# A change to a kernel

A Trainium2 kernel in raw Bass. Each change is traced through the code before it is run; then its result is given, and at the end why.

## The inputs

From the reference program:

~~~python
kernel_name = 'mk_gnn_resnorm_d1_gnn_r8_608c05'
~~~

The reference program's inputs, by name, type and shape:

~~~text
x: float32 [6250, 256]
src: int32 [200000]
dst: int32 [200000]
L0_gnn_W_gc: float32 [256, 256]
L0_gnn_b_gc: float32 [256]
L0_gnn_W_res: float32 [256, 256]
L0_gnn_b_res: float32 [256]
L0_gnn_Wg: float32 [256, 64]
L0_gnn_bg: float32 [64]
L0_gnn_w1: float32 [64, 256, 512]
L0_gnn_b1: float32 [64, 512]
L0_gnn_w2: float32 [64, 512, 256]
L0_gnn_b2: float32 [64, 256]
L0_gnn_gamma: float32 [256]
L0_gnn_beta: float32 [256]
~~~

## The kernel

This version passes the check below. Parts that the changes do not touch are left out, as marked.

~~~python
import concourse.bass as bass
from concourse import mybir
from contextlib import ExitStack
F32 = mybir.dt.float32
BF16 = mybir.dt.bfloat16
I32 = mybir.dt.int32
U32 = mybir.dt.uint32
I16 = mybir.dt.int16
ALU = mybir.AluOpType
ACT = mybir.ActivationFunctionType
AX = mybir.AxisListType
P = 128
N, D, EDGES = 6250, 256, 200000
H, EX, TOPK, CAP = 512, 64, 2, 1024
BN_EPS = LN_EPS = 1e-5
NT = -(-N // P)
LAST = N - (NT - 1) * P
NPAD = NT * P
EB = -(-EDGES // (P * P))
EFULL = EDGES // P
ETAIL = EDGES - EFULL * P
CPG = 8
COLS = EB * P
GCOLS = COLS // CPG
RING = 6
HOTS = 2
GROUPS = -(-EDGES // (P * CPG))
STEPS = -(-GROUPS // RING)
LASTQ = GROUPS - (STEPS - 1) * RING
HB = 32
HQ = 2
HSTEPS = -(-(-(-EDGES // P)) // (HQ * HB))
SLOTCH = CAP // P
SC = EX * SLOTCH
MAIN = 3
TG = 7
NB = NT // TG
PAD_SRC = NPAD - 1
PAD_DST = 50 * P
UNUSED = 1.0e6
POOL_SCALES = tuple(range(2, NB))
DVE_NORMS = 4
DK, HK = D // P, H // P
def graph_moe_kernel(nc, x, src, dst, W_gc, b_gc, W_res, b_res, Wg, bg, w1, b1, w2, b2, gamma, beta, out):
    ctx = ExitStack()
    with ctx:
        def sb(name, shape, dt=F32):
            return ctx.enter_context(nc.sbuf_tensor(name, shape, dt))
        def sem(name):
            return ctx.enter_context(nc.semaphore(name))
        table = nc.dram_tensor("table", (NPAD, D), F32, kind="Internal").ap()
        nodes = nc.dram_tensor("nodes", (NPAD, D), F32, kind="Internal").ap()
        y2 = nc.dram_tensor("y2", (TOPK * NPAD, D), F32, kind="Internal").ap()
        xs = sb("xs", [P, NT, D])
        acc = sb("acc", [P, NT, D + 1])
        ident = sb("ident", [P, P])
        ones = sb("ones", [P, P])
        ones_last = sb("ones_last", [P, P])
        pcol = sb("pcol", [P, 1])
        iota_f = sb("iota_f", [P, P])
        iota_b = sb("iota_b", [P, P], BF16)
# ... lines 62 to 69 left out
        acc_flat = acc[:, :, :].rearrange("p t d -> p (t d)")
        raw_src = acc_flat[:, 0:COLS].bitcast(I32).rearrange("p (b e) -> p b e", e=P)
        raw_dst = acc_flat[:, COLS:2 * COLS].bitcast(I32).rearrange("p (b e) -> p b e", e=P)
        loT = acc_flat[:, 2 * COLS:2 * COLS + COLS // 2].bitcast(BF16)
        hiT = acc_flat[:, 2 * COLS + COLS // 2:3 * COLS].bitcast(BF16)
        srcT = sb("srcT", [P, COLS])
        dstT = sb("dstT", [P, COLS])
        high0 = RING // 2 * CPG * (D + 1)
        stage = sb("stage", [P, high0 + CPG * P])
        ring_low = sb("ring", [P, RING // 2, CPG, D + 1])
        ring_high = stage[:, 0:high0].rearrange("p (q j r) -> p q j r", q=RING // 2, j=CPG)
        ring_idx = sb("ring_idx", [P, RING, CPG], I32)
        hot_low = sb("hot", [P, CPG, P])
        hot = (hot_low[:, :, :], stage[:, high0:high0 + CPG * P].rearrange("p (j d) -> p j d", j=CPG))
        slots = sb("slots", [P, 2, SC], I32)
        hotx = slots[:, :, :].rearrange("p a s -> p (a s)").bitcast(F32).rearrange("p (j d) -> p j d", j=CPG)
        dstx = sb("dstx", [P, CPG])
        dstq = sb("dstq", [P, HOTS, CPG])
        neg_tile = sb("neg_tile", [P, NT])
        neg_base = sb("neg_base", [P, GCOLS])
        mnmx = sb("mnmx", [P, 2, EB])
        rng_f = sb("rng_f", [EB, 2, P // CPG])
        rng_i = sb("rng_i", [EB, 2, P // CPG], I32)
        rng = sb("rng", [1, 2, GCOLS])
        code = sb("code", [1, GCOLS], I32)
        deg = sb("deg", [P, NT])
        rs = sb("rs", [P, NT])
# ... lines 97 to 138 left out
        def piece(n):
            taken_to[0] += n
            return arena[:, taken_to[0] - n:taken_to[0]]
# ... lines 142 to 151 left out
        mean, var, vroot, scale = xS, yS, tS[:, 0:DK, :].rearrange("p c r -> p (c r)"), tS[:, DK:2 * DK, :].rearrange("p c r -> p (c r)")
        slot_idx = sb("slot_idx", [P, 2, 2, MAIN], I32)
        xtra_idx = sb("xtra_idx", [P, 2], I32)
        stats = srcT[:, 0:TG * 6].rearrange("p (t s) -> p t s", s=6)
        mv = srcT[:, TG * 6:TG * 6 + 2 * NT].rearrange("p (t s) -> p t s", s=2)
        banks = [ctx.enter_context(nc.psum_tensor(f"bank{i}", [P, 512], F32)) for i in range(8)]
        lo_hot = stage[:, 0:HQ * HB * P // 2].bitcast(BF16).rearrange("p (b n c) -> p b n c", b=HQ, c=HB)
        hi0 = HQ * HB * P // 2
        hi_hot = stage[:, hi0:hi0 + HQ * HB * NT // 2].bitcast(BF16).rearrange("p (b t c) -> p b t c", b=HQ, c=HB)
        ring_flat = ring_low[:, :, :, :].rearrange("p a b c -> p (a b c)")
        iota_n = ring_flat[:, 0:P * HB // 2].bitcast(BF16).rearrange("p (n c) -> p n c", c=HB)
        s0 = 2 * TG * D
        SFX = 656
        sfx = stage[0:1, s0:s0 + 2 * SFX].rearrange("o (a g) -> o a g", a=2)
        code_f = stage[0:1, s0 + 2 * SFX:s0 + 2 * SFX + GCOLS]
        sfx_one = code[:, :].bitcast(F32)
        scaled = stage[:, 0:2 * TG * D].rearrange("p (b t d) -> p b t d", b=2, t=TG)
        ini = sem("ini")
        const_p = sem("const_p")
        const_d = sem("const_d")
        src_loaded, dst_loaded, x_loaded, w_loaded = sem("src_loaded"), sem("dst_loaded"), sem("x_loaded"), sem("w_loaded")
        srch_f, dst_f = sem("srch_f"), sem("dst_f")
        tr_done, tr_copied = sem("tr_done"), sem("tr_copied")
        hots_ready, hist_mm = sem("hots_ready"), sem("hist_mm")
        mm_tr, mm_red, mm_row, nb_done = sem("mm_tr"), sem("mm_red"), sem("mm_row"), sem("nb_done")
        deg_ready, deg_sqrt, rs_ready = sem("deg_ready"), sem("deg_sqrt"), sem("rs_ready")
        h_ready = sem("h_ready")
        table_buf = [sem("table_buf0"), sem("table_buf1")]
        acc_zero = sem("acc_zero")
        code_ready = sem("code_ready")
        idx_ready = sem("idx_ready")
# ... lines 183 to 215 left out
        def nth(e, par):
            return e // 2 if isinstance(e, int) else (e - par) // 2
        def landed(e, par):
            return nth(e, par) * 16 + 16
        def prior_scatter(e, par):
            return nth(e, par) * 16
        def out_bank(k):
            return banks[6 + k % 2][:, 0:D]
        def ring(q):
            return ring_low[:, q, :, :] if q < RING // 2 else ring_high[:, q - RING // 2, :, :]
        block = ctx.enter_context(nc.Block())
        T_BANKS = (4, 5, 6, 7)
        NTR = -(-EB // 4)
        LISTS = 3
        def group_code(eng, g):
            return eng.value_load(code[0:1, bass.ds(g, 1)], min_val=0, max_val=(1 << 24) - 1)
        def field(eng, c, k):
            return nc.s_assert_within(eng.snap((c >> (6 * k)) & 63), 0, NT if k > 1 else NT - 1,
                                      skip_runtime_bounds_check_because="the tables hold tiles below NT")
        def a_tile(t):
            return nc.s_assert_within(t, 0, NT - 1, skip_runtime_bounds_check_because="the codes hold tiles below NT")
        DEPTH = 3
        def ticks_of_group(eng, c, tick):
            before = field(eng, c, 2)
            now = field(eng, c, 3)
            with eng.If(now > before):
                i = a_tile(before)
                def behind(k, stage):
                    with eng.If(i > k - 1):
                        stage(nc.s_assert_within(i - k, 0, NT - 1 - k,
                                                 skip_runtime_bounds_check_because="the branch holds it above zero"))
                tick(i, behind)
# ... lines 248 to 252 left out
                    def behind(k, stage):
                        with eng.If(t > k - 1):
                            stage(nc.s_assert_within(t - k, 0, NT - 1 - k,
                                                     skip_runtime_bounds_check_because="the branch holds it above zero"))
                    tick(t, behind)
            for t in range(NT, NT + DEPTH):
                def behind(k, stage):
                    if t - k < NT:
                        stage(t - k)
                tick(None, behind)
        def inv_sqrt(dve, r, s, d):
            dve.reciprocal(r, s)
            dve.drain()
            dve.tensor_tensor(s, r, r, ALU.mult)
            dve.drain()
            dve.tensor_tensor(s, s, d, ALU.mult)
            dve.drain()
            dve.tensor_scalar(s, s, -0.5, 1.5, ALU.mult, ALU.add)
            dve.drain()
            dve.tensor_tensor(r, r, s, ALU.mult)
        @block.sync
        def _(sp):
            sp.wait_ge(ini, 1)
            for raw, edges, loaded in ((raw_src, src, src_loaded), (raw_dst, dst, dst_loaded)):
# ... lines 277 to 279 left out
                sp.dma_start(raw[0:r, nb, :], edges[nb * P * P:EFULL * P].rearrange("(r e) -> r e", e=P)).then_inc(loaded, 16)
                sp.dma_start(raw[r:r + 1, nb, 0:ETAIL], edges[EFULL * P:EDGES].rearrange("(r e) -> r e", r=1)).then_inc(loaded, 16)
            sp.dma_start(xs[:, 0:NT - 1, :], x[0:(NT - 1) * P, :].rearrange("(t p) d -> p t d", p=P)).then_inc(x_loaded, 16)
            sp.dma_start(xs[0:LAST, NT - 1, :], x[(NT - 1) * P:N, :]).then_inc(x_loaded, 16)
            sp.dma_start(wgc[:, :, :], W_gc.rearrange("(k p) n -> p k n", p=P)).then_inc(w_loaded, 16)
            sp.dma_start(wres[:, :, :], W_res.rearrange("(k p) n -> p k n", p=P)).then_inc(w_loaded, 16)
# ... lines 286 to 290 left out
            y2v = y2.rearrange("(p r) d -> p (r d)", p=P)
            with sp.Fori(0, TOPK * NPAD // P // 2) as i:
                sp.dma_start(y2v[:, bass.ds(i * (2 * D), 2 * D)], zeros[:, :]).then_inc(y2_zeroed, 16)
            sp.wait_ge(mm_red, 1)
            sp.dma_start(rng[0:1, 0, :], rng_f[:, 0, :]).then_inc(mm_row, 16)
            sp.dma_start(rng[0:1, 1, :], rng_f[:, 1, :]).then_inc(mm_row, 16)
            for g in range(NB):
                sp.wait_ge(h_ready, g + 1)
                tv = table[g * TG * P:(g + 1) * TG * P, :].rearrange("(t p) r -> p t r", p=P)
                sp.dma_start(tv, scaled[:, g % 2, :, :]).then_inc(table_buf[g % 2], 16)
            def weights(e, par, first):
                if not first:
                    for k in range(MAIN):
                        sp.wait_ge(l1_done[k], e - 1)
                sp.dma_start(w1s[:, par, :, :], w1[bass.ds(e, 1), :, :].rearrange("o (k p) h -> p (o k) h", p=P)).then_inc(w1_in[par], 16)
                if not first:
                    for k in range(MAIN):
                        sp.wait_ge(l2_done[k], e - 1)
                    sp.wait_ge(out_ready, MAIN * e - MAIN)
                sp.dma_start(w2s[:, par, :, :], w2[bass.ds(e, 1), :, :].rearrange("o (j p) d -> p (o j) d", p=P)).then_inc(w2_in[par], 16)
                sp.dma_start(b2s[:, par, :], b2[bass.ds(e, 1), :].rearrange("o d -> (o d)").partition_broadcast(P)).then_inc(b2_in[par], 16)
# ... lines 312 to 340 left out
            sp.dma_start(out[(NT - 1) * P:N, :], acc[0:LAST, NT - 1, 0:D]).then_inc(stored, 16)
            sp.wait_ge(stored, 16 * (NB + 1))
        @block.gpsimd
        def _(pool):
            pool.iota(iota_f[:, :], pattern=[[1, P]], base=0, channel_multiplier=0,
                      allow_small_or_imprecise_dtypes=True).then_inc(const_p, 1)
            pool.iota(iota_b[:, :], pattern=[[1, P]], base=0, channel_multiplier=0,
                      allow_small_or_imprecise_dtypes=True).then_inc(const_p, 1)
            pool.iota(pcol[:, :], pattern=[[0, 1]], base=0, channel_multiplier=1,
                      allow_small_or_imprecise_dtypes=True).then_inc(const_p, 1)
            pool.iota(iota_s[:, :], pattern=[[1, SC]], base=0, channel_multiplier=0,
                      allow_small_or_imprecise_dtypes=True).then_inc(const_p, 1)
            pool.iota(neg_tile[:, :], pattern=[[-P, NT]], base=0, channel_multiplier=0,
                      allow_small_or_imprecise_dtypes=True).then_inc(const_p, 1)
            pool.iota(hnum[:, :, :], pattern=[[NT, TOPK], [1, NT]], base=1, channel_multiplier=0,
                      allow_small_or_imprecise_dtypes=True).then_inc(const_p, 1)
            pool.memset(acc_flat[:, 3 * COLS:], 0.0).then_inc(acc_zero, 1)
            pool.iota(iota_n, pattern=[[1, P], [0, HB]], base=0, channel_multiplier=0,
                      allow_small_or_imprecise_dtypes=True).then_inc(const_p, 1)
            pool.wait_ge(rs_ready, 1)
            pool.memset(ring_low[:, :, :, D:D + 1], 1.0).then_inc(const_p, 1)
            pool.memset(acc_flat[:, 0:3 * COLS], 0.0).then_inc(acc_zero, 1)
            pool.wait_ge(const_p, 8)
            node_reg, row_reg = pool.alloc_register("last_node"), pool.alloc_register("last_row")
            pool.reg_mov(node_reg, N - 1)
            pool.reg_mov(row_reg, TOPK * NPAD - 1)
            last_node, last_row = node_reg, row_reg
            def start():
                pool.sem_inc(pool_starts, 1)
            for q in range(2):
                pool.wait_ge(table_buf[q], 16 * ((NB + 1 - q) // 2))
            def gather(it, first, final=False):
                for q in range(LASTQ if final else RING):
                    if first and q == RING // 2:
                        pool.wait_ge(code_ready, 1)
                        pool.memset(ring_high[:, :, :, D:D + 1], 1.0).then_inc(high_ones, 1)
                    pool.wait_ge(idx_ready, it * RING + (q + 1))
                    if not first:
                        pool.wait_ge(acc_added, it * RING + (q - RING + 1))
                    start()
                    for j in range(CPG):
                        pool.indirect_dma_start(
                            out=ring(q)[:, j, 0:D], out_offset=None, in_=table[:, :],
                            in_offset=bass.IndirectOffsetOnAxis(ap=ring_idx[:, q, j:j + 1], axis=0),
                            bounds_check=last_node, oob_is_err=False).then_inc(gath[q], 16)
# ... lines 386 to 396 left out
            def load_slots(e, par, first):
                if not first:
                    pool.wait_ge(tokens_t, e - 1)
                    start()
                pool.tensor_copy(slot_idx[:, par, 0, :], gidx[:, bass.ds(e * SLOTCH, MAIN)]).then_inc(slot_copied, 1)
                pool.wait_ge(slot_copied, e + 1)
                start()
                for k in range(MAIN):
                    pool.indirect_dma_start(
                        out=xg[:, par, k, :], out_offset=None, in_=nodes[:, :],
                        in_offset=bass.IndirectOffsetOnAxis(ap=slot_idx[:, par, 0, k:k + 1], axis=0),
                        bounds_check=last_node, oob_is_err=False).then_inc(gathered[par][k], 16)
# ... lines 409 to 448 left out
            def chunks_of(e):
                return pool.value_load(nch_i[0:1, bass.ds(e, 1)], min_val=1, max_val=SLOTCH)
            def expert(e, par, first, ahead=True):
                extra_chunks(e, chunks_of(e))
                if ahead:
                    load_slots(e + 2, par, False)
                store_slots(e, par, first)
# ... lines 456 to 471 left out
            for g in POOL_SCALES:
                yv = acc[:, g * TG:(g + 1) * TG, 0:D]
                pool.tensor_tensor(yv, yv, scale[:, :].unsqueeze(1).to_broadcast([P, TG, D]), ALU.mult).then_inc(pool_scaled, 1)
        @block.scalar
        def _(act):
            n = 0
            for which in range(LISTS):
                target = (loT, hiT, dstT)[which]
                for c in range(NTR):
# ... lines 481 to 483 left out
                    n += 1
            act.wait_ge(deg_ready, 1)
            act.activation(tmp[:, :], deg[:, :], ACT.Sqrt).then_inc(deg_sqrt, 1)
            act.sem_inc(nd_stored, 16)
            act.sem_inc(nd_yst, 1)
            act.wait_ge(b1_t, 1)
            act.activation(b1T[:, :, :], banks[3][:, 0:HK * EX], ACT.Copy)
            act.drain()
            act.wait_ge(code_ready, 1)
            def indices(it, q, first):
                if not first:
                    act.wait_ge(gath[q], it * (16 * CPG))
                act.activation(ring_idx[:, q, :], srcT[:, bass.ds((it * RING + q) * CPG, CPG)], ACT.Copy).then_inc(idx_ready, 1)
            def tick(i, behind):
                if i is not None:
                    act.wait_ge(nd_deg, i + 1)
                    act.activation(mS[:, :], acc[:, bass.ds(i, 1), 0:D], ACT.Copy)
                    act.activation(xS[:, :], xs[:, bass.ds(i, 1), :], ACT.Copy).then_inc(nd_in, 1)
                    act.activation(tmp[:, bass.ds(i, 1)], deg[:, bass.ds(i, 1)], ACT.Sqrt).then_inc(nd_sqrt, 1)
                def transposed_y(t):
                    act.wait_ge(nd_ytr, t + 1)
                    act.activation(ytS[:, :, :], banks[5][:, 0:D], ACT.Copy).then_inc(nd_yt, 1)
# ... lines 506 to 509 left out
                def keep_y(t):
                    act.wait_ge(nd_y, t + 1)
                    act.dma_start(nodes[bass.ds(t * P, P), :], yS[:, :]).then_inc(nd_stored, 16)
                    act.activation(acc[:, bass.ds(t, 1), 0:D], yS[:, :], ACT.Copy).then_inc(nd_yst, 1)
                behind(1, keep_y)
                if i is not None:
# ... lines 516 to 522 left out
                    act.drain()
                    act.activation(r, s, ACT.Identity, scale=r).then_inc(nd_root, 1)
            LEAD = RING
            for q in range(LEAD):
                indices(0, q, True)
            def step(it, first):
                for q in range(RING):
                    ahead = q + LEAD
                    indices(it + ahead // RING, ahead % RING, first and ahead < RING)
                    ticks_of_group(act, group_code(act, it * RING + q), tick)
# ... lines 533 to 557 left out
                def hidden(k):
                    for j in range(HK):
                        last = act.activation(h1[:, k, j, :], banks[2 + k][:, j * P:(j + 1) * P], ACT.Gelu,
                                              bias=b1e[:, j:j + 1])
                    last.then_inc(h1_ready[k], 1)
# ... lines 563 to 584 left out
            def normalise(g):
                act.wait_ge(roots_ready, g + 1)
                for t in range(TG if g < NB - 1 else TG - DVE_NORMS):
                    tile = g * TG + t
                    last = act.activation(acc[:, tile, 0:D], acc[:, tile, 0:D], ACT.Identity, bias=deg[:, tile:tile + 1],
                                          scale=rs[:, tile:tile + 1])
                last.then_inc(normed, 1)
            for g in range(NB):
                act.wait_ge(lnvar_ready, g + 1)
                act.activation(tmp[:, g * TG:(g + 1) * TG], deg[:, g * TG:(g + 1) * TG], ACT.Sqrt).then_inc(lnvar_sqrt, 1)
                if g:
                    normalise(g - 1)
            normalise(NB - 1)
        @block.vector
        def _(dve):
# ... lines 600 to 607 left out
            dve.memset(valid[:, :], 1.0)
            dve.wait_ge(const_p, 6)
            dve.tensor_scalar(ident[:, :], iota_f[:, :], pcol[:, 0:1], None, ALU.is_equal)
            dve.tensor_scalar(tri[:, :], iota_f[:, :], pcol[:, 0:1], None, ALU.is_gt)
            dve.drain()
            dve.tensor_scalar(valid[:, NT - 1:NT], pcol[:, :], float(LAST), None, ALU.is_lt)
            dve.drain()
# ... lines 615 to 617 left out
            dve.wait_ge(src_loaded, 48)
            s_lo, s_hi = stage[:, 0:COLS].bitcast(I32), stage[:, COLS:2 * COLS].bitcast(I32)
            flat = raw_src[:, :, :].rearrange("p b e -> p (b e)")
            dve.tensor_scalar(s_lo, flat, P - 1, None, ALU.bitwise_and)
            dve.drain()
            dve.tensor_copy(stage[:, 2 * COLS:3 * COLS], s_lo).then_inc(srch_f, 1)
            dve.tensor_scalar(s_hi, flat, 7, None, ALU.arith_shift_right)
            dve.drain()
            dve.tensor_copy(stage[:, 3 * COLS:4 * COLS], s_hi).then_inc(srch_f, 1)
            dve.wait_ge(dst_loaded, 48)
            dstf = srcT[:, :]
            dve.tensor_copy(dstf, raw_dst[:, :, :].rearrange("p b e -> p (b e)")).then_inc(dst_f, 1)
            dve.drain()
            dv = dstf.rearrange("p (b e) -> p b e", e=P)
            dve.tensor_reduce(mnmx[:, 0, :], dv, op=ALU.min, axis=AX.X)
            dve.tensor_reduce(mnmx[:, 1, :], dv, op=ALU.max, axis=AX.X).then_inc(dst_f, 1)
            dve.wait_ge(tr_copied, 2 * NTR)
            dve.wait_ge(const_p, 7)
            def hist(i, first):
                for q in range(HQ):
                    if not first:
                        dve.wait_ge(hist_mm, i * HQ + (q - HQ + 1))
                    cols = bass.ds((i * HQ + q) * HB, HB)
                    dve.tensor_tensor(lo_hot[:, q, :, :], iota_n, loT[:, cols].unsqueeze(1).to_broadcast([P, P, HB]),
                                      ALU.is_equal)
                    dve.tensor_tensor(hi_hot[:, q, :, :], iota_n[:, 0:NT, :],
                                      hiT[:, cols].unsqueeze(1).to_broadcast([P, NT, HB]),
                                      ALU.is_equal).then_inc(hots_ready, 1)
            hist(0, True)
            with dve.Fori(1, HSTEPS) as i:
                hist(i, False)
            dve.wait_ge(tr_copied, LISTS * NTR)
            dve.scalar_tensor_tensor(srcT[:, :], hiT[:, :], float(P), loT[:, :], ALU.mult, ALU.add)
            dve.wait_ge(hist_mm, HQ * HSTEPS)
            dve.tensor_scalar(deg[:, :], banks[0][:, 0:NT], 1.0, None, ALU.max).then_inc(deg_ready, 1)
            dve.wait_ge(deg_sqrt, 1)
            inv_sqrt(dve, rs[:, :], tmp[:, :], deg[:, :])
            dve.drain().then_inc(rs_ready, 1)
            def scale_nodes(g):
                if g >= 2:
                    dve.wait_ge(table_buf[g % 2], 16 * (g // 2))
                for t in range(TG):
                    tile = g * TG + t
                    last = dve.tensor_scalar(scaled[:, g % 2, t, :], xs[:, tile, :], rs[:, tile:tile + 1], None, ALU.mult)
                last.then_inc(h_ready, 1)
            dve.wait_ge(x_loaded, 32)
            scale_nodes(0)
            scale_nodes(1)
            dve.wait_ge(mm_tr, 1)
            mt = banks[1][0:EB, 0:2 * P].rearrange("p (a g c) -> p a g c", a=2, c=CPG)
            dve.tensor_reduce(rng_f[:, 0, :], mt[:, 0, :, :], op=ALU.min, axis=AX.X)
# ... lines 669 to 673 left out
            dve.drain()
            dve.tensor_scalar(rng_f[:, :, :], rng_i[:, :, :], float(NT - 1), None, ALU.min).then_inc(mm_red, 1)
            dve.memset(sfx[:, :, :], float(NT))
            dve.memset(sfx_one[:, :], 1.0)
            for g in range(2, NB):
                scale_nodes(g)
            dve.wait_ge(mm_row, 32)
            dve.tensor_copy(sfx[:, 0, 0:GROUPS], rng[:, 0, 0:GROUPS])
            a, k = 0, 1
            while k < GROUPS:
                dve.drain()
# ... lines 685 to 696 left out
            dve.drain()
            dve.tensor_copy(code[:, :], code_f[:, :]).then_inc(code_ready, 1)
            dve.wait_ge(nb_done, 1)
            dve.tensor_scalar(neg_base[:, :], banks[1][:, 0:GCOLS], -float(P), None, ALU.mult)
            dve.wait_ge(acc_zero, 2)
            dve.wait_ge(w_loaded, 16 * 7)
            dve.tensor_tensor(bias[:, :], bias[:, :], yS[:, :], ALU.add)
            dve.drain()
            extra = dve.alloc_register("dve_extra")
            dve.reg_mov(extra, 0)
            def one_hots(it, q, first=False):
                g = it * RING + q
                if not (first and q < HOTS):
                    dve.wait_ge(group_mm, it * RING + (q - HOTS + 1))
                dve.tensor_scalar(dstq[:, q % HOTS, :], dstT[:, bass.ds(g * CPG, CPG)], neg_base[:, bass.ds(g, 1)], None, ALU.add)
                dve.drain()
                dve.tensor_tensor(hot[q % HOTS], iota_b[:, :].unsqueeze(1).to_broadcast([P, CPG, P]),
                                  dstq[:, q % HOTS, :].unsqueeze(2).to_broadcast([P, CPG, P]), ALU.is_equal).then_inc(hot_ready, 1)
            def extras(g, c):
                first_tile, last_tile = field(dve, c, 0), field(dve, c, 1)
                with dve.If(last_tile > first_tile):
                    with dve.Fori(first_tile + 1, last_tile + 1) as tile:
                        t = a_tile(tile)
                        dve.reg_add(extra, extra, 1)
                        n = dve.snap(extra, min_val=1, max_val=GROUPS * NT)
                        dve.drain()
                        dve.tensor_scalar(dstx[:, :], dstT[:, bass.ds(g * CPG, CPG)], neg_tile[:, bass.ds(t, 1)], None, ALU.add)
                        dve.drain()
                        dve.tensor_tensor(hotx[:, :, :], iota_b[:, :].unsqueeze(1).to_broadcast([P, CPG, P]),
                                          dstx[:, :].unsqueeze(2).to_broadcast([P, CPG, P]), ALU.is_equal).then_inc(hotx_ready, 1)
                        dve.drain()
                        dve.wait_ge(groupx_mm, n)
                        dve.tensor_tensor(acc[:, bass.ds(t, 1), :], acc[:, bass.ds(t, 1), :],
                                          banks[2][:, 0:D + 1], ALU.add)
                return first_tile
            def tick(i, behind):
                if i is not None:
                    dve.drain()
                    dve.tensor_scalar(deg[:, bass.ds(i, 1)], acc[:, bass.ds(i, 1), D:D + 1], 1.0, None, ALU.max).then_inc(nd_deg, 1)
                def project(t):
                    r = rs[:, bass.ds(t, 1)]
                    dve.wait_ge(nd_root, t + 1)
                    dve.wait_ge(nd_proj, t + 1)
                    dve.wait_ge(nd_stored, t * 16 + 16)
                    dve.wait_ge(nd_yst, t + 1)
                    dve.tensor_tensor(yS[:, :], banks[4][:, D:2 * D], bias[:, :], ALU.add)
                    dve.drain()
                    dve.scalar_tensor_tensor(yS[:, :], banks[4][:, 0:D], r, yS[:, :], ALU.mult, ALU.add).then_inc(nd_y, 1)
# ... lines 745 to 798 left out
            def step(it, first, final=False):
                for q in range(LASTQ if final else RING):
                    g = it * RING + q
                    if q + 1 < (LASTQ if final else RING):
                        one_hots(it, q + 1, first)
                    elif not final:
                        one_hots(it + 1, 0)
                    c = group_code(dve, g)
                    first_tile = extras(g, c)
                    dve.drain()
                    dve.wait_ge(group_mm, g + 1)
                    dve.tensor_tensor(acc[:, bass.ds(first_tile, 1), :], acc[:, bass.ds(first_tile, 1), :],
                                      banks[q % 2][:, 0:D + 1], ALU.add).then_inc(acc_added, 1)
                    ticks_of_group(dve, c, tick)
# ... lines 813 to 852 left out
            def to_sbuf(e):
                dve.wait_ge(tokens_t, e + 1)
                dve.tensor_copy(xgT[:, 0:2, :, :], banks[0][:, :])
                dve.tensor_copy(xgT[:, 2, :, :], banks[1][:, 0:D]).then_inc(tokens_s, 1)
            nextra = dve.alloc_register("dve_nextra")
            dve.reg_mov(nextra, 0)
            def extra_chunks(e, par, nch):
                with dve.If(nch > MAIN):
                    with dve.Fori(MAIN, nch) as k:
                        dve.reg_add(nextra, nextra, 1)
                        n = dve.snap(nextra, min_val=1, max_val=EX * SLOTCH)
                        dve.wait_ge(xtra_t, n)
                        dve.tensor_copy(xgTx[:, :, :], banks[1][:, D:2 * D]).then_inc(xtra_s, 1)
                        dve.wait_ge(b2_in[par], landed(e, par))
                        dve.wait_ge(xtra_l2, n)
                        dve.tensor_tensor(outx[:, :], banks[6][:, 0:D], b2s[:, par, :], ALU.add).then_inc(xtra_out, 1)
            def expert(e, par, first, final=False):
                nch = dve.value_load(nch_i[0:1, bass.ds(e, 1)], min_val=1, max_val=SLOTCH)
                extra_chunks(e, par, nch)
                if not final:
                    to_sbuf(e + 1)
                dve.wait_ge(b2_in[par], landed(e, par))
                for k in range(MAIN):
                    dve.wait_ge(l2_done[k], e + 1)
                    if not first:
                        dve.wait_ge(scattered[par][k], prior_scatter(e, par))
                    dve.tensor_tensor(outs[:, par, k, :], out_bank(k), b2s[:, par, :], ALU.add).then_inc(out_ready, 1)
# ... lines 880 to 912 left out
            def group_roots(g):
                v, root = deg[:, g * TG:(g + 1) * TG], rs[:, g * TG:(g + 1) * TG]
                dve.wait_ge(lnvar_sqrt, g + 1)
                inv_sqrt(dve, root, tmp[:, g * TG:(g + 1) * TG], v)
                dve.drain()
                dve.scalar_tensor_tensor(v, mv[:, g * TG:(g + 1) * TG, 0], -1.0, root, ALU.mult, ALU.mult).then_inc(roots_ready, 1)
# ... lines 919 to 945 left out
        def _(pe):
            pe.wait_ge(const_d, 1)
            n = 0
            for which in range(LISTS):
# ... lines 950 to 952 left out
                else:
                    pe.wait_ge(dst_f, 1)
                    lists = srcT[:, :]
                for c in range(NTR):
# ... lines 957 to 962 left out
                    n += 1
            pe.wait_ge(dst_f, 2)
            for a in range(2):
                last = pe.transpose(banks[1][0:EB, a * P:(a + 1) * P], mnmx[:, a, :], ident[:, :])
            last.then_inc(mm_tr, 1)
            def hist(i, first, final=False):
                for q in range(HQ):
                    pe.wait_ge(hots_ready, i * HQ + (q + 1))
                    for c in range(HB):
                        last = pe.matmul(banks[0][:, 0:NT], lo_hot[:, q, :, c], hi_hot[:, q, :, c],
                                         start=first and q == 0 and c == 0, stop=final and q == HQ - 1 and c == HB - 1,
                                         skip_group_check=True)
                    last.then_inc(hist_mm, 1)
            hist(0, True)
            with pe.Fori(1, HSTEPS - 1) as i:
                hist(i, False)
            hist(HSTEPS - 1, False, True)
            pe.wait_ge(mm_row, 32)
            pe.matmul(banks[1][:, 0:GCOLS], ones[0:1, :], rng[0:1, 0, :], start=True, stop=True).then_inc(nb_done, 1)
            pe.wait_ge(code_ready, 1)
            extra = pe.alloc_register("pe_extra")
            pe.reg_mov(extra, 0)
            def multiply(bank, hots, q, done):
                for j in range(CPG):
                    last = pe.matmul(bank[:, 0:D + 1], hots[:, j, :], ring(q)[:, j, :], start=j == 0, stop=j == CPG - 1)
                last.then_inc(done, 1)
# ... lines 989 to 991 left out
                def places(t):
                    pe.wait_ge(nd_pick, t + (DEPTH + 1))
                    pe.matmul(banks[2][:, 5 * EX:6 * EX], tri[:, :], picked[:, :], start=True, stop=False)
                    pe.matmul(banks[2][:, 5 * EX:6 * EX], ones_b[:, :], taken[:, :], start=False, stop=True).then_inc(nd_rank, 1)
                behind(2, places)
                def slots(t):
                    pe.wait_ge(nd_sel, t + (DEPTH + 1))
                    for k in range(TOPK):
                        for a in range(2):
                            last = pe.matmul(banks[6 + a][:, :], lo1[:, k, a, :], sel[:, k, :], start=False, stop=False,
                                             skip_group_check=True)
                    last.then_inc(nd_slot, 1)
# ... lines 1004 to 1010 left out
                def transpose_y(t):
                    pe.wait_ge(nd_y, t + 1)
                    for k in range(DK):
                        last = pe.transpose(banks[5][:, k * P:(k + 1) * P], yS[:, k * P:(k + 1) * P], ident[:, :])
                    last.then_inc(nd_ytr, 1)
# ... lines 1016 to 1023 left out
                def logits(t):
                    pe.wait_ge(nd_yt, t + 1)
                    for k in range(DK):
                        last = pe.matmul(banks[5][:, D:D + EX], ytS[:, k, :], wg[:, k, :], start=k == 0, stop=k == DK - 1)
                    last.then_inc(nd_logit, 1)
# ... lines 1029 to 1039 left out
            def step(it, first, final=False):
                for q in range(LASTQ if final else RING):
                    g = it * RING + q
                    c = group_code(pe, g)
                    first_tile, last_tile = field(pe, c, 0), field(pe, c, 1)
                    pe.wait_ge(gath[q], it * (16 * CPG) + 16 * CPG)
                    if first and q == RING // 2:
                        pe.wait_ge(high_ones, 1)
                    pe.wait_ge(hot_ready, g + 1)
                    if not (first and q < 2):
                        pe.wait_ge(acc_added, g - 1)
                    multiply(banks[q % 2], hot[q % HOTS], q, group_mm)
                    with pe.If(last_tile > first_tile):
                        with pe.Fori(first_tile + 1, last_tile + 1) as t:
                            pe.reg_add(extra, extra, 1)
                            n = pe.snap(extra, min_val=1, max_val=GROUPS * NT)
                            pe.wait_ge(hotx_ready, n)
                            multiply(banks[2], hotx, q, groupx_mm)
                    ticks_of_group(pe, c, tick)
# ... lines 1059 to 1068 left out
            def transpose_tokens(e, par):
                for k in range(MAIN):
                    pe.wait_ge(gathered[par][k], prior_scatter(e, par) + 16)
                    for c in range(DK):
                        last = pe.transpose(banks[k // 2][:, (k % 2) * D + c * P:(k % 2) * D + (c + 1) * P],
                                            xg[:, par, k, c * P:(c + 1) * P], ident[:, :])
                last.then_inc(tokens_t, 1)
            def first_layer(bank, par, xt, done):
                for j in range(HK):
                    for c in range(DK):
                        last = pe.matmul(bank[:, j * P:(j + 1) * P], w1s[:, par, c, j * P:(j + 1) * P], xt[:, c, :],
                                         start=c == 0, stop=c == DK - 1)
                last.then_inc(done, 1)
            def second_layer(dst, par, h, *done):
                for j in range(HK):
                    last = pe.matmul(dst, h[:, j, :], w2s[:, par, j, :], start=j == 0, stop=j == HK - 1)
                return last
# ... lines 1086 to 1155 left out
_INS = ['x', 'src', 'dst', 'L0_gnn_W_gc', 'L0_gnn_b_gc', 'L0_gnn_W_res', 'L0_gnn_b_res', 'L0_gnn_Wg', 'L0_gnn_bg',
        'L0_gnn_w1', 'L0_gnn_b1', 'L0_gnn_w2', 'L0_gnn_b2', 'L0_gnn_gamma', 'L0_gnn_beta']
_OUTS = [((6250, 256), 'float32')]
def kernel(**inputs):
# ... lines 1160 to 1165 left out
    for name in _INS:
        a = _np.ascontiguousarray(inputs[name])
        arrays[f"in_{name}_dram"] = a
        args.append(nc.dram_tensor(f"in_{name}_dram", a.shape, _mybir.dt.from_np(a.dtype), kind="ExternalInput").ap())
    for i, (shape, dtype) in enumerate(_OUTS):
        dt = _mybir.dt.from_np(_np.dtype(dtype))
        args.append(nc.dram_tensor(f"out_{i}_dram", shape, dt, kind="ExternalOutput").ap())
# ... lines 1173 to 1176 left out
~~~

## The check

Each version is built for the chip and then run in the instruction-level simulator with its race detector on. The run must end, and the outputs must be finite and agree with the reference within bounds. A version can fail by a data race, a semaphore race, a deadlock, NaN or inf, wrong values, a read of memory that it has not written, or a refusal by the build. The simulator fills memory that was never written with NaN and refuses most reads of bytes that still belong to an earlier tile.

## Change 1, to the kernel above

~~~diff
--- before.py
+++ after.py
@@ -29,7 +29,6 @@
 LASTQ = GROUPS - (STEPS - 1) * RING
 HB = 32
 HQ = 2
-HSTEPS = -(-(-(-EDGES // P)) // (HQ * HB))
 SLOTCH = CAP // P
 SC = EX * SLOTCH
 MAIN = 3
@@ -41,6 +40,9 @@
 POOL_SCALES = tuple(range(2, NB))
 DVE_NORMS = 4
 DK, HK = D // P, H // P
+LO = 64
+HI = NPAD // LO
+HBATCH = -(-(-(-EDGES // P)) // HB)
 def graph_moe_kernel(nc, x, src, dst, W_gc, b_gc, W_res, b_res, Wg, bg, w1, b1, w2, b2, gamma, beta, out):
     ctx = ExitStack()
     with ctx:
@@ -55,6 +57,8 @@
         acc = sb("acc", [P, NT, D + 1])
         ident = sb("ident", [P, P])
         ones = sb("ones", [P, P])
+        eye_hi = sb("eye_hi", [LO, P])
+        deg_lo = sb("deg_lo", [LO, 2, NT])
         ones_last = sb("ones_last", [P, P])
         pcol = sb("pcol", [P, 1])
         iota_f = sb("iota_f", [P, P])
@@ -70,8 +74,6 @@
         acc_flat = acc[:, :, :].rearrange("p t d -> p (t d)")
         raw_src = acc_flat[:, 0:COLS].bitcast(I32).rearrange("p (b e) -> p b e", e=P)
         raw_dst = acc_flat[:, COLS:2 * COLS].bitcast(I32).rearrange("p (b e) -> p b e", e=P)
-        loT = acc_flat[:, 2 * COLS:2 * COLS + COLS // 2].bitcast(BF16)
-        hiT = acc_flat[:, 2 * COLS + COLS // 2:3 * COLS].bitcast(BF16)
         srcT = sb("srcT", [P, COLS])
         dstT = sb("dstT", [P, COLS])
         high0 = RING // 2 * CPG * (D + 1)
@@ -83,6 +85,8 @@
         hot = (hot_low[:, :, :], stage[:, high0:high0 + CPG * P].rearrange("p (j d) -> p j d", j=CPG))
         slots = sb("slots", [P, 2, SC], I32)
         hotx = slots[:, :, :].rearrange("p a s -> p (a s)").bitcast(F32).rearrange("p (j d) -> p j d", j=CPG)
+        loT = hot_low[:, :, :].rearrange("p j d -> p (j d)")[:, 0:COLS // 2].bitcast(BF16)
+        hiT = slots[:, 0:2, :].rearrange("p a s -> p (a s)").bitcast(F32)[:, 0:COLS // 2].bitcast(BF16)
         dstx = sb("dstx", [P, CPG])
         dstq = sb("dstq", [P, HOTS, CPG])
         neg_tile = sb("neg_tile", [P, NT])
@@ -155,17 +159,20 @@
         stats = srcT[:, 0:TG * 6].rearrange("p (t s) -> p t s", s=6)
         mv = srcT[:, TG * 6:TG * 6 + 2 * NT].rearrange("p (t s) -> p t s", s=2)
         banks = [ctx.enter_context(nc.psum_tensor(f"bank{i}", [P, 512], F32)) for i in range(8)]
-        lo_hot = stage[:, 0:HQ * HB * P // 2].bitcast(BF16).rearrange("p (b n c) -> p b n c", b=HQ, c=HB)
-        hi0 = HQ * HB * P // 2
-        hi_hot = stage[:, hi0:hi0 + HQ * HB * NT // 2].bitcast(BF16).rearrange("p (b t c) -> p b t c", b=HQ, c=HB)
+        lo_hot = stage[:, 0:HQ * HB * LO // 2].bitcast(BF16).rearrange("p (b n c) -> p b n c", b=HQ, c=HB)
+        hi0 = HQ * HB * LO // 2
+        hi_hot = stage[:, hi0:hi0 + HQ * HB * HI // 2].bitcast(BF16).rearrange("p (b t c) -> p b t c", b=HQ, c=HB)
         ring_flat = ring_low[:, :, :, :].rearrange("p a b c -> p (a b c)")
-        iota_n = ring_flat[:, 0:P * HB // 2].bitcast(BF16).rearrange("p (n c) -> p n c", c=HB)
-        s0 = 2 * TG * D
+        iota_n = ring_flat[:, 0:HI * HB // 2].bitcast(BF16).rearrange("p (n c) -> p n c", c=HB)
+        GB = TG * D
+        s0 = 3 * GB
         SFX = 656
         sfx = stage[0:1, s0:s0 + 2 * SFX].rearrange("o (a g) -> o a g", a=2)
         code_f = stage[0:1, s0 + 2 * SFX:s0 + 2 * SFX + GCOLS]
         sfx_one = code[:, :].bitcast(F32)
-        scaled = stage[:, 0:2 * TG * D].rearrange("p (b t d) -> p b t d", b=2, t=TG)
+        scaled = [home[:, b * GB:(b + 1) * GB].rearrange("p (t d) -> p t d", t=TG)
+                  for home in (stage, ring_flat) for b in range(3)]
+        SCALED = len(scaled)
         ini = sem("ini")
         const_p = sem("const_p")
         const_d = sem("const_d")
@@ -173,10 +180,11 @@
         srch_f, dst_f = sem("srch_f"), sem("dst_f")
         tr_done, tr_copied = sem("tr_done"), sem("tr_copied")
         hots_ready, hist_mm = sem("hots_ready"), sem("hist_mm")
+        hist_out, hist_nodes = sem("hist_out"), sem("hist_nodes")
         mm_tr, mm_red, mm_row, nb_done = sem("mm_tr"), sem("mm_red"), sem("mm_row"), sem("nb_done")
         deg_ready, deg_sqrt, rs_ready = sem("deg_ready"), sem("deg_sqrt"), sem("rs_ready")
         h_ready = sem("h_ready")
-        table_buf = [sem("table_buf0"), sem("table_buf1")]
+        ha_ready, table_first, table_rest = sem("ha_ready"), sem("table_first"), sem("table_rest")
         acc_zero = sem("acc_zero")
         code_ready = sem("code_ready")
         idx_ready = sem("idx_ready")
@@ -223,6 +231,7 @@
             return banks[6 + k % 2][:, 0:D]
         def ring(q):
             return ring_low[:, q, :, :] if q < RING // 2 else ring_high[:, q - RING // 2, :, :]
+        iota_ps = banks[5][:, 3 * P:4 * P]
         block = ctx.enter_context(nc.Block())
         T_BANKS = (4, 5, 6, 7)
         NTR = -(-EB // 4)
@@ -291,13 +300,10 @@
             y2v = y2.rearrange("(p r) d -> p (r d)", p=P)
             with sp.Fori(0, TOPK * NPAD // P // 2) as i:
                 sp.dma_start(y2v[:, bass.ds(i * (2 * D), 2 * D)], zeros[:, :]).then_inc(y2_zeroed, 16)
-            sp.wait_ge(mm_red, 1)
-            sp.dma_start(rng[0:1, 0, :], rng_f[:, 0, :]).then_inc(mm_row, 16)
-            sp.dma_start(rng[0:1, 1, :], rng_f[:, 1, :]).then_inc(mm_row, 16)
             for g in range(NB):
-                sp.wait_ge(h_ready, g + 1)
+                sp.wait_ge((h_ready, ha_ready)[g % 2], g // 2 + 1)
                 tv = table[g * TG * P:(g + 1) * TG * P, :].rearrange("(t p) r -> p t r", p=P)
-                sp.dma_start(tv, scaled[:, g % 2, :, :]).then_inc(table_buf[g % 2], 16)
+                sp.dma_start(tv, scaled[g % SCALED]).then_inc(table_rest if g else table_first, 16)
             def weights(e, par, first):
                 if not first:
                     for k in range(MAIN):
@@ -354,21 +360,22 @@
                       allow_small_or_imprecise_dtypes=True).then_inc(const_p, 1)
             pool.iota(hnum[:, :, :], pattern=[[NT, TOPK], [1, NT]], base=1, channel_multiplier=0,
                       allow_small_or_imprecise_dtypes=True).then_inc(const_p, 1)
-            pool.memset(acc_flat[:, 3 * COLS:], 0.0).then_inc(acc_zero, 1)
-            pool.iota(iota_n, pattern=[[1, P], [0, HB]], base=0, channel_multiplier=0,
+            pool.iota(iota_n, pattern=[[1, HI], [0, HB]], base=0, channel_multiplier=0,
                       allow_small_or_imprecise_dtypes=True).then_inc(const_p, 1)
-            pool.wait_ge(rs_ready, 1)
-            pool.memset(ring_low[:, :, :, D:D + 1], 1.0).then_inc(const_p, 1)
-            pool.memset(acc_flat[:, 0:3 * COLS], 0.0).then_inc(acc_zero, 1)
-            pool.wait_ge(const_p, 8)
+            pool.memset(acc_flat[:, 2 * COLS:], 0.0).then_inc(acc_zero, 1)
+            pool.wait_ge(srch_f, 2)
+            pool.wait_ge(dst_f, 1)
+            pool.memset(acc_flat[:, 0:2 * COLS], 0.0).then_inc(acc_zero, 1)
             node_reg, row_reg = pool.alloc_register("last_node"), pool.alloc_register("last_row")
             pool.reg_mov(node_reg, N - 1)
             pool.reg_mov(row_reg, TOPK * NPAD - 1)
             last_node, last_row = node_reg, row_reg
             def start():
                 pool.sem_inc(pool_starts, 1)
-            for q in range(2):
-                pool.wait_ge(table_buf[q], 16 * ((NB + 1 - q) // 2))
+            pool.wait_ge(table_first, 16)
+            pool.wait_ge(table_rest, 16 * (NB - 1))
+            pool.memset(ring_low[:, :, :, D:D + 1], 1.0).then_inc(const_p, 1)
+            pool.wait_ge(const_p, 8)
             def gather(it, first, final=False):
                 for q in range(LASTQ if final else RING):
                     if first and q == RING // 2:
@@ -486,10 +493,19 @@
             act.activation(tmp[:, :], deg[:, :], ACT.Sqrt).then_inc(deg_sqrt, 1)
             act.sem_inc(nd_stored, 16)
             act.sem_inc(nd_yst, 1)
+            act.wait_ge(x_loaded, 32)
+            act.wait_ge(rs_ready, 1)
+            for g in range(1, NB, 2):
+                for t in range(TG):
+                    tile = g * TG + t
+                    last = act.activation(scaled[g][:, t, :], xs[:, tile, :], ACT.Identity, scale=rs[:, tile:tile + 1])
+                last.then_inc(ha_ready, 1)
+            act.wait_ge(mm_red, 1)
+            act.dma_start(rng[0:1, 0, :], rng_f[:, 0, :]).then_inc(mm_row, 16)
+            act.dma_start(rng[0:1, 1, :], rng_f[:, 1, :]).then_inc(mm_row, 16)
             act.wait_ge(b1_t, 1)
             act.activation(b1T[:, :, :], banks[3][:, 0:HK * EX], ACT.Copy)
             act.drain()
-            act.wait_ge(code_ready, 1)
             def indices(it, q, first):
                 if not first:
                     act.wait_ge(gath[q], it * (16 * CPG))
@@ -525,6 +541,7 @@
             LEAD = RING
             for q in range(LEAD):
                 indices(0, q, True)
+            act.wait_ge(code_ready, 1)
             def step(it, first):
                 for q in range(RING):
                     ahead = q + LEAD
@@ -608,6 +625,7 @@
             dve.memset(valid[:, :], 1.0)
             dve.wait_ge(const_p, 6)
             dve.tensor_scalar(ident[:, :], iota_f[:, :], pcol[:, 0:1], None, ALU.is_equal)
+            dve.tensor_scalar(eye_hi[:, :], iota_f[0:LO, :], -float(LO), pcol[0:LO, 0:1], ALU.add, ALU.is_equal)
             dve.tensor_scalar(tri[:, :], iota_f[:, :], pcol[:, 0:1], None, ALU.is_gt)
             dve.drain()
             dve.tensor_scalar(valid[:, NT - 1:NT], pcol[:, :], float(LAST), None, ALU.is_lt)
@@ -618,10 +636,10 @@
             dve.wait_ge(src_loaded, 48)
             s_lo, s_hi = stage[:, 0:COLS].bitcast(I32), stage[:, COLS:2 * COLS].bitcast(I32)
             flat = raw_src[:, :, :].rearrange("p b e -> p (b e)")
-            dve.tensor_scalar(s_lo, flat, P - 1, None, ALU.bitwise_and)
+            dve.tensor_scalar(s_lo, flat, LO - 1, None, ALU.bitwise_and)
             dve.drain()
             dve.tensor_copy(stage[:, 2 * COLS:3 * COLS], s_lo).then_inc(srch_f, 1)
-            dve.tensor_scalar(s_hi, flat, 7, None, ALU.arith_shift_right)
+            dve.tensor_scalar(s_hi, flat, 6, None, ALU.arith_shift_right)
             dve.drain()
             dve.tensor_copy(stage[:, 3 * COLS:4 * COLS], s_hi).then_inc(srch_f, 1)
             dve.wait_ge(dst_loaded, 48)
@@ -633,36 +651,39 @@
             dve.tensor_reduce(mnmx[:, 1, :], dv, op=ALU.max, axis=AX.X).then_inc(dst_f, 1)
             dve.wait_ge(tr_copied, 2 * NTR)
             dve.wait_ge(const_p, 7)
-            def hist(i, first):
-                for q in range(HQ):
+            def hist(i, first, n=HQ):
+                for q in range(n):
                     if not first:
                         dve.wait_ge(hist_mm, i * HQ + (q - HQ + 1))
                     cols = bass.ds((i * HQ + q) * HB, HB)
-                    dve.tensor_tensor(lo_hot[:, q, :, :], iota_n, loT[:, cols].unsqueeze(1).to_broadcast([P, P, HB]),
-                                      ALU.is_equal)
-                    dve.tensor_tensor(hi_hot[:, q, :, :], iota_n[:, 0:NT, :],
-                                      hiT[:, cols].unsqueeze(1).to_broadcast([P, NT, HB]),
+                    dve.tensor_tensor(lo_hot[:, q, :, :], iota_n[:, 0:LO, :],
+                                      loT[:, cols].unsqueeze(1).to_broadcast([P, LO, HB]), ALU.is_equal)
+                    dve.tensor_tensor(hi_hot[:, q, :, :], iota_n[:, :, :],
+                                      hiT[:, cols].unsqueeze(1).to_broadcast([P, HI, HB]),
                                       ALU.is_equal).then_inc(hots_ready, 1)
             hist(0, True)
-            with dve.Fori(1, HSTEPS) as i:
+            with dve.Fori(1, HBATCH // HQ) as i:
                 hist(i, False)
+            hist(HBATCH // HQ, False, HBATCH % HQ)
             dve.wait_ge(tr_copied, LISTS * NTR)
-            dve.scalar_tensor_tensor(srcT[:, :], hiT[:, :], float(P), loT[:, :], ALU.mult, ALU.add)
-            dve.wait_ge(hist_mm, HQ * HSTEPS)
-            dve.tensor_scalar(deg[:, :], banks[0][:, 0:NT], 1.0, None, ALU.max).then_inc(deg_ready, 1)
+            dve.scalar_tensor_tensor(srcT[:, :], hiT[:, :], float(LO), loT[:, :], ALU.mult, ALU.add)
+            dve.wait_ge(hist_mm, HBATCH)
+            dve.tensor_copy(deg_lo[:, :, :], banks[0][0:LO, 0:HI].rearrange("p (t a) -> p a t", a=2)).then_inc(hist_out, 1)
+            dve.wait_ge(hist_nodes, 1)
+            dve.tensor_scalar(deg[:, :], banks[0][:, P:P + NT], 1.0, None, ALU.max).then_inc(deg_ready, 1)
             dve.wait_ge(deg_sqrt, 1)
             inv_sqrt(dve, rs[:, :], tmp[:, :], deg[:, :])
             dve.drain().then_inc(rs_ready, 1)
             def scale_nodes(g):
-                if g >= 2:
-                    dve.wait_ge(table_buf[g % 2], 16 * (g // 2))
+                if g >= SCALED:
+                    dve.wait_ge(table_first, 16)
                 for t in range(TG):
                     tile = g * TG + t
-                    last = dve.tensor_scalar(scaled[:, g % 2, t, :], xs[:, tile, :], rs[:, tile:tile + 1], None, ALU.mult)
+                    last = dve.tensor_scalar(scaled[g % SCALED][:, t, :], xs[:, tile, :], rs[:, tile:tile + 1], None, ALU.mult)
                 last.then_inc(h_ready, 1)
             dve.wait_ge(x_loaded, 32)
             scale_nodes(0)
-            scale_nodes(1)
+            scale_nodes(2)
             dve.wait_ge(mm_tr, 1)
             mt = banks[1][0:EB, 0:2 * P].rearrange("p (a g c) -> p a g c", a=2, c=CPG)
             dve.tensor_reduce(rng_f[:, 0, :], mt[:, 0, :, :], op=ALU.min, axis=AX.X)
@@ -675,8 +696,8 @@
             dve.tensor_scalar(rng_f[:, :, :], rng_i[:, :, :], float(NT - 1), None, ALU.min).then_inc(mm_red, 1)
             dve.memset(sfx[:, :, :], float(NT))
             dve.memset(sfx_one[:, :], 1.0)
-            for g in range(2, NB):
-                scale_nodes(g)
+            scale_nodes(4)
+            scale_nodes(6)
             dve.wait_ge(mm_row, 32)
             dve.tensor_copy(sfx[:, 0, 0:GROUPS], rng[:, 0, 0:GROUPS])
             a, k = 0, 1
@@ -701,6 +722,8 @@
             dve.wait_ge(acc_zero, 2)
             dve.wait_ge(w_loaded, 16 * 7)
             dve.tensor_tensor(bias[:, :], bias[:, :], yS[:, :], ALU.add)
+            dve.drain()
+            dve.tensor_copy(iota_ps, iota_f[:, :])
             dve.drain()
             extra = dve.alloc_register("dve_extra")
             dve.reg_mov(extra, 0)
@@ -710,7 +733,7 @@
                     dve.wait_ge(group_mm, it * RING + (q - HOTS + 1))
                 dve.tensor_scalar(dstq[:, q % HOTS, :], dstT[:, bass.ds(g * CPG, CPG)], neg_base[:, bass.ds(g, 1)], None, ALU.add)
                 dve.drain()
-                dve.tensor_tensor(hot[q % HOTS], iota_b[:, :].unsqueeze(1).to_broadcast([P, CPG, P]),
+                dve.tensor_tensor(hot[q % HOTS], iota_ps.unsqueeze(1).to_broadcast([P, CPG, P]),
                                   dstq[:, q % HOTS, :].unsqueeze(2).to_broadcast([P, CPG, P]), ALU.is_equal).then_inc(hot_ready, 1)
             def extras(g, c):
                 first_tile, last_tile = field(dve, c, 0), field(dve, c, 1)
@@ -722,7 +745,7 @@
                         dve.drain()
                         dve.tensor_scalar(dstx[:, :], dstT[:, bass.ds(g * CPG, CPG)], neg_tile[:, bass.ds(t, 1)], None, ALU.add)
                         dve.drain()
-                        dve.tensor_tensor(hotx[:, :, :], iota_b[:, :].unsqueeze(1).to_broadcast([P, CPG, P]),
+                        dve.tensor_tensor(hotx[:, :, :], iota_ps.unsqueeze(1).to_broadcast([P, CPG, P]),
                                           dstx[:, :].unsqueeze(2).to_broadcast([P, CPG, P]), ALU.is_equal).then_inc(hotx_ready, 1)
                         dve.drain()
                         dve.wait_ge(groupx_mm, n)
@@ -965,18 +988,21 @@
             for a in range(2):
                 last = pe.transpose(banks[1][0:EB, a * P:(a + 1) * P], mnmx[:, a, :], ident[:, :])
             last.then_inc(mm_tr, 1)
-            def hist(i, first, final=False):
-                for q in range(HQ):
+            def hist(i, first, n=HQ, final=False):
+                for q in range(n):
                     pe.wait_ge(hots_ready, i * HQ + (q + 1))
                     for c in range(HB):
-                        last = pe.matmul(banks[0][:, 0:NT], lo_hot[:, q, :, c], hi_hot[:, q, :, c],
-                                         start=first and q == 0 and c == 0, stop=final and q == HQ - 1 and c == HB - 1,
+                        last = pe.matmul(banks[0][0:LO, 0:HI], lo_hot[:, q, :, c], hi_hot[:, q, :, c],
+                                         start=first and q == 0 and c == 0, stop=final and q == n - 1 and c == HB - 1,
                                          skip_group_check=True)
                     last.then_inc(hist_mm, 1)
             hist(0, True)
-            with pe.Fori(1, HSTEPS - 1) as i:
+            with pe.Fori(1, HBATCH // HQ) as i:
                 hist(i, False)
-            hist(HSTEPS - 1, False, True)
+            hist(HBATCH // HQ, False, HBATCH % HQ, True)
+            pe.wait_ge(hist_out, 1)
+            pe.matmul(banks[0][:, P:P + NT], ident[0:LO, :], deg_lo[:, 0, :], start=True, stop=False)
+            pe.matmul(banks[0][:, P:P + NT], eye_hi[:, :], deg_lo[:, 1, :], start=False, stop=True).then_inc(hist_nodes, 1)
             pe.wait_ge(mm_row, 32)
             pe.matmul(banks[1][:, 0:GCOLS], ones[0:1, :], rng[0:1, 0, :], start=True, stop=True).then_inc(nb_done, 1)
             pe.wait_ge(code_ready, 1)
~~~

### Trace

1. The diff in order:
 - Constants: HSTEPS goes; LO=64, HI=98 and HBATCH arrive.
 - New SBUF tensors `eye_hi` and `deg_lo`.
 - `loT` moves to `hot_low`, `hiT` to `slots`.
 - `lo_hot` and `iota_n` shrink, `hi_hot` grows; `s0` becomes 3*GB; `scaled` becomes six slots over `stage` and `ring_flat`.
 - Semaphores hist_out, hist_nodes, ha_ready, table_first and table_rest arrive; table_buf goes. `iota_ps` is banks[5] columns 384:512.
 - Sync: the `rng` copies leave and the table stores use new semaphores.
 - GpSimd: the acc memsets and the ones memset are reordered.
 - Scalar: odd groups are scaled here, the `rng` copies are issued here, and the `code_ready` wait moves down.
 - Vector: `eye_hi`, split by 64, new histogram loop, `deg_lo` copy, even groups, `iota_ps`.
 - Tensor: 64x98 histogram in bank 0, then two matmuls into columns 128:177.

2. Histogram counts. There are 1563 edge columns, so HBATCH=49. Both engines run i=0, Fori 1..23, then `hist(24, False, 1...)`. The first trip waits for nothing. At i=1, q=0 the wait is `hist_mm` ≥ 1, freeing half 0. The last batch, 48, waits for 47, which means batch 46 has released half 0. Its columns are 1536:1568, inside 1664 and covering 1562. The total is 49, which is what `dve.wait_ge(hist_mm, HBATCH)` asks for. Tensor's last wait is hots_ready ≥ 49, and 49 increments exist. The counts balance.

3. Degree values. Is the 64x98 count unfolded correctly? Node = 64*hi+lo with hi=2t+a, so node = 128t+64a+lo. `"p (t a) -> p a t"` gives exactly that. `ident[0:LO, :]` sends lo to partition lo. `eye_hi` is true where column-64 equals the partition, sending lo to 64+lo. The two matmuls have start True then False on columns 128:177. The first one's clear of bank 0 touches only bits, and Vector's copy out is already complete through hist_out. Vector reads `deg` after hist_nodes. Source reconstruction uses `float(LO)`, matching `LO - 1` and the shift by 6. Values to 97 are exact in BF16. The result agrees with the old one.

4. New homes for the lists. `loT` takes 832 words of the 1024 in `hot_low`; `hiT` takes 832 of the 1024 in `slots`. Could a one-hot overwrite them early? Vector's last read is the `srcT` reconstruction, and `one_hots`/`hotx` come much later on the same engine, behind many drains. Their writer is Scalar, acknowledged through `tr_copied`. Closed.

5. Stage extents. `lo_hot` is 2048 words and `hi_hot` 3136, ending at 5184. The three scaled slots end at 5376; sfx runs to 6688; code_f to 6896; stage has 7192. Now sfx/code_f overlap `hot[1]` (6168:7192) and part of ring_high. `hot[1]` is first written by Vector after the `code` copy and later drains. ring_high is written by GpSimd only after `pool.wait_ge(code_ready, 1)` at q=3, before its ones memset and gathers. No overlap in time.

6. Scaled slots. Even groups 0,2,4 on Vector use slots 0,2,4; group 6 reuses slot 0 after `table_first` ≥ 16, incremented only by group 0's store. Scalar fills 1,3,5 after rs_ready, which a Vector drain raises and which follows all histogram reads. Sync waits h 1, ha 1, h 2, ha 2, h 3, ha 3, h 4. Each is supplied in that order. `table_rest` gets 6 increments of 16, and the wait is for all 96, so no partial count is relied on. `iota_n` (1568 words of ring_flat) is overwritten only after its last reads.

7. Could there be a cycle? Scalar needs x_loaded and rs_ready, then mm_red; Vector raises mm_red before scaling groups 4 and 6, and only afterwards waits mm_row. Group 6 needs Sync's group 0 store, already issuable. Tensor's mm_row wait follows its histogram work. No cycle appears.

8. Ones column. The memset now comes after both table waits, so no store is still reading ring_low. const_p is 7 after iota_n and 8 after the memset; the gathers follow the wait for 8. Vector's waits of 6 and 7 keep their meaning.

9. Acc clearing. `srch_f` ≥ 2 follows both reads of raw_src through the drain, and `dst_f` ≥ 1 is raised by the only printed reader of raw_dst. mnmx reads srcT. acc beyond 2*COLS no longer holds lists. Vector waits acc_zero ≥ 2 before accumulating.

10. Early `indices`. Is `srcT` complete before Scalar reads it? Its writer precedes the drain raising rs_ready, and Scalar waited for that. Gathers 0..2 have no code_ready wait of their own on GpSimd, and need only ring_low, the table and ring_idx. Scalar waits code_ready before reading `code`. Safe.

11. `iota_ps`. Vector writes FP32 into PSUM, which is legal, and each `tensor_tensor` has one PSUM tensor input, within the limit in the Trainium skill's "PSUM — Partial Sum Buffer". Printed writers of bank 5 reach columns 0:256 (`transpose_y`) and 256:320 (`logits`); columns 384:512 are untouched. The initial list transposes in bank 5 were all counted in tr_copied.

12. That page also says two engines on one bank and quadrant collide even at disjoint columns. Can Vector's next `one_hots` read bank 5 during `transpose_y`, Scalar's copy, or `logits`? Tensor starts `transpose_y(t)` on nd_y from `project(t)`. If Vector consumes nd_logit for t before leaving that tick, the chain nd_y, nd_ytr, nd_yt, nd_logit puts every bank 5 access before the next one-hot. If it does so a tick later, they are unordered. The consuming part of Vector's tick (choose) is left out. `keep_y`, the Scalar copy and the logits all sit one tick behind with `project`, and `places` asks for picks at the start of the tick two behind, which fits a choice made within the same tick. This stays the open risk.

13. SBUF growth is 512+392 bytes per partition; the total cannot be formed.

14. Weighing: counts, extents and hand-overs close on printed lines. The riskiest new access is the bank 5 read of `iota_ps`. The printed part of its closure is `pe.wait_ge(nd_y, t + 1)` with the nd_yt wait before logits; its last link is unseen. A pass is forecast, with a bank conflict as the main alternative.

Verdict before the run: it passes the check (chance of passing: 66 in 100).

### Result

The version failed with a data race.

~~~text
RaceCondition: Single-core race (core 0)
WRITE(stage) without proper synchronization with prior op WRITE(stage) which is DVE instruction #147, but this WRITE is only synchronized with DVE instructions through #146.
Prior Instruction I-2906 : DVE Memset out=[dt.float32@stage_set+5376:[[7192, 1], [1, 1312]]] mode=Const constant=1111752704 
Current Instruction I-2924 : DVE TensorCopy wait:S[mm_row]>=32 out=[dt.float32@stage_set+5376:[[7192, 1], [1, 196]]] in=[dt.float32@rng_set:[[416, 1], [1, 196]]] 
~~~

## Trying a fix

The message names two Vector writes of `stage`. The prior one, DVE instruction #147, is `dve.memset(sfx[:, :, :], float(NT))`: 1312 words from 5376. The current one, `dve.tensor_copy(sfx[:, 0, 0:GROUPS], rng[:, 0, 0:GROUPS])`, writes 196 of them. Its `mm_row` wait reaches back through Scalar's copies to `mm_red`, raised just before the memset, hence "through #146". Formerly `scale_nodes(g)` waited on `table_buf` for stores that followed an `h_ready` raised after the memset; this carried its completion. The new `if g >= SCALED:` branch waits only for group 0's store, whose `h_ready` precedes the memset. A repair that keeps these two overlapping writes must supply completion of the memset before the copy. A Vector drain there does so without restoring two buffers, and covers the `sfx_one` memset too. No other printed place shows the same slip.

~~~diff
--- before.py
+++ after.py
@@ -699,4 +699,5 @@
             scale_nodes(4)
             scale_nodes(6)
+            dve.drain()
             dve.wait_ge(mm_row, 32)
             dve.tensor_copy(sfx[:, 0, 0:GROUPS], rng[:, 0, 0:GROUPS])
~~~

The drain stands after both memsets and before the overlapping copy, so #147 is complete before the same words are rewritten. It changes no semaphore count and needs no space. It adds no cycle, because the earlier Vector scaling needs only group 0's store. What remains is a second fault behind this one: the bank 5 reads through `iota_ps`, the moved lists, or the unseen SBUF users. The printed hand-overs for these mostly close, so a pass is more likely than not. Chance of passing: 77 in 100.

The patched version passed the check.

The run confirms that a Vector drain between the two `sfx` writes satisfies the race detector; the patched version was not run on a chip. The patch cures the fault, since the drain orders the memset before the copy, and every part of the change stays. It gives up only Vector's overlap across that point. The drain could as well stand straight after the `sfx_one` memset or after `dve.wait_ge(mm_row, 32)`. The bank 5 risk of step 12 was tested in the detector by this run, which reported nothing there.

## Why change 1 failed

The deciding rule comes from the message: a same-engine overwrite on Vector needs proof that the earlier write completed. The old code supplied that proof by accident: `scale_nodes(4)` waited for `table_buf[0]` at 32, which needed group 2's store and so `h_ready` at 3.

On a chip, harm is unlikely (not run). The Trainium skill's page "TensorE: Matmul & The Clock Gate" gives VectorE a strict FIFO. Its page "VectorE: DVE Perf Modes" has a held next op start only once the earlier ones have finished, lets one that is not held start earlier, and gives a measured stale read that one intervening op removes. Here `sfx_one` and fourteen scalings intervene. That measurement is of reads after writes, not of two writes.

The trace in hindsight. Step 7 quoted the deciding fact, that Vector raises `mm_red` "before scaling groups 4 and 6, and only afterwards waits mm_row", but used it only to rule out a cycle. Step 5 compared `sfx` with other buffers' extents and never ordered Vector's own two writes to `sfx`. Step 6 checked the new `table_first` wait for slot reuse alone. No step listed what the removed `table_buf[g % 2]` waits had also ordered. Step 14 then wrote that the hand-overs "close on printed lines", which was not so for these two writes, and put the main risk at bank 5 instead.

The bank 5 reads of step 12 are present unchanged in the patched version. That version passed the simulator, whose detector reported no bank conflict on the paths run; it was not run on a chip. The counts and extents in steps 2 to 6 hold on recount.

To carry over. When a change removes or weakens semaphore waits on an engine, trace each remaining wait back to the last instruction of that same engine it proves complete, and check that every later read or overwrite of data that the engine itself wrote is still covered or has a drain.
